# A change to a kernel

A Trainium2 kernel in Tile for eight cores. Each change is traced through the code before it is run; then its result is given, and at the end why.

## The inputs

From the reference program:

~~~python
kernel_name = 'mk_xattn_seq_d2_seqx_r4_6cfafa'
~~~

The reference program's inputs, by name, type and shape, before any split over the cores:

~~~text
x: bfloat16 [16, 256, 512]
ctx_2048: bfloat16 [16, 256, 512]
mask_1x1xSxS2_fc1: bfloat16 [1, 1, 256, 256]
mask_Bx1xSxS2_ff1: bfloat16 [16, 1, 256, 256]
L0_xattn_ln1_s: bfloat16 [512]
L0_xattn_ln1_b: bfloat16 [512]
L0_xattn_w_qkv: bfloat16 [512, 1536]
L0_xattn_b_qkv: bfloat16 [1536]
L0_xattn_w_ao: bfloat16 [512, 512]
L0_xattn_b_ao: bfloat16 [512]
L0_xattn_ln2_s: bfloat16 [512]
L0_xattn_ln2_b: bfloat16 [512]
L0_xattn_w_q: bfloat16 [512, 512]
L0_xattn_b_q: bfloat16 [512]
L0_xattn_w_kv: bfloat16 [512, 1024]
L0_xattn_b_kv: bfloat16 [1024]
L0_xattn_w_co: bfloat16 [512, 512]
L0_xattn_b_co: bfloat16 [512]
L0_xattn_ln3_s: bfloat16 [512]
L0_xattn_ln3_b: bfloat16 [512]
L0_xattn_w1: bfloat16 [512, 2048]
L0_xattn_b1: bfloat16 [2048]
L0_xattn_w2: bfloat16 [2048, 512]
L0_xattn_b2: bfloat16 [512]
L1_xattn_theta_w: bfloat16 [128, 256]
L1_xattn_theta_b: bfloat16 [128]
L1_xattn_phi_w: bfloat16 [128, 256]
L1_xattn_phi_b: bfloat16 [128]
L1_xattn_g_w: bfloat16 [128, 256]
L1_xattn_g_b: bfloat16 [128]
L1_xattn_w_w: bfloat16 [256, 128]
L1_xattn_w_b: bfloat16 [256]
L1_xattn_bn_gamma: bfloat16 [256]
L1_xattn_bn_beta: bfloat16 [256]
L1_xattn_bn_mean: bfloat16 [256]
L1_xattn_bn_var: bfloat16 [256]
~~~

## The kernel

This version passes the check below.

~~~python
import concourse.bass as bass
import concourse.tile as tile
from concourse import mybir
from concourse.masks import make_identity
F32 = mybir.dt.float32
BF = mybir.dt.bfloat16
AF = mybir.ActivationFunctionType
OP = mybir.AluOpType
CORES = ("core_a", "core_b", "hbm")
EPS = 1e-5
SHIFT = 20.0
SCALE = 1.0 / (32.0 ** 0.5)
ROWS = [
    ("L0_xattn_ln1_s", 4), ("L0_xattn_ln1_b", 4), ("L0_xattn_b_qkv", 12),
    ("L0_xattn_ln2_s", 4), ("L0_xattn_ln2_b", 4), ("L0_xattn_b_q", 4), ("L0_xattn_b_kv", 8),
    ("L0_xattn_ln3_s", 4), ("L0_xattn_ln3_b", 4), ("L0_xattn_b1", 16),
    ("L1_xattn_theta_b", 1), ("L1_xattn_w_b", 2), ("L1_xattn_bn_gamma", 2),
    ("L1_xattn_bn_beta", 2), ("L1_xattn_bn_mean", 2), ("L1_xattn_bn_var", 2),
]
def input_shard_spec():
    return {
        "x": (CORES, None, None),
        "ctx_2048": (CORES, None, None),
        "mask_Bx1xSxS2_ff1": (CORES, None, None, None),
    }
def kernel(tc, ins, outs):
    nc = tc.nc
    out = outs[0]
    g = {k.replace("L0_xattn_", "").replace("L1_xattn_", "l1_"): v for k, v in ins.items()}
    with tc.sbuf_pool(name="const", bufs=1) as C, tc.sbuf_pool(name="big", bufs=1) as BIG, tc.sbuf_pool(name="work", bufs=2) as W, \
            tc.psum_pool(name="ps_sc", bufs=2) as PSC, tc.psum_pool(name="ps_cx", bufs=1) as PCX, tc.psum_pool(name="ps_dn", bufs=1) as PDN, \
            tc.psum_pool(name="ps_pj", bufs=2) as PPJ:
        def pj(dt=F32, w=512):
            return PPJ.tile([128, w], dt, name="pj", tag="pj")
        nc.scalar.preload_act_table_set("natural_log_exp_and_others")
        x_sb = C.tile([128, 4, 512], BF, name="x_sb")
        xv = ins["x"].rearrange("b (t p) h -> p b t h", p=128)
        for b in range(2):
            nc.sync.dma_start(out=x_sb[:, 2 * b:2 * b + 2, :], in_=xv[:, b])
        rofs = {}
        rows = []
        for gi_, names in enumerate((ROWS[:3], ROWS[3:])):
            rt = C.tile([128, 128], BF, name=f"rows{gi_}")
            nc.gpsimd.memset(rt[:], 0.0)
            r = 0
            for nm, n in names:
                rofs[nm.replace("L0_xattn_", "").replace("L1_xattn_", "l1_")] = (gi_, r)
                if gi_ == 0:
                    nc.scalar.dma_start(out=rt[r:r + n, :], in_=ins[nm].rearrange("(j p) -> j p", p=128))
                r += n
            rows.append(rt)
        def kview(nm):
            return g[nm].rearrange("(k p) n -> p k n", p=128)
        w_qkv = BIG.tile([128, 4, 1536], BF, name="w_qkv", tag="b0")
        for c in range(3):
            nc.sync.dma_start(out=w_qkv[:, :, c * 512:(c + 1) * 512], in_=kview("w_qkv")[:, :, c * 512:(c + 1) * 512])
        m1_nat = C.tile([128, 2, 256], BF, name="m1_nat")
        nc.sync.dma_start(out=m1_nat[:], in_=ins["mask_1x1xSxS2_fc1"].rearrange("a b (t p) k -> p (a b t) k", p=128))
        for nm, n in ROWS[3:]:
            gi_, r = rofs[nm.replace("L0_xattn_", "").replace("L1_xattn_", "l1_")]
            nc.sync.dma_start(out=rows[1][r:r + n, :], in_=ins[nm].rearrange("(j p) -> j p", p=128))
        c_sb = C.tile([128, 4, 512], BF, name="c_sb")
        nc.sync.dma_start(out=c_sb[:], in_=ins["ctx_2048"].rearrange("b (t p) h -> p (b t) h", p=128))
        wA = BIG.tile([128, 4, 2048], BF, name="wA", tag="b1")
        w_kv, w_ao, w_q = wA[:, :, 0:1024], wA[:, :, 1024:1536], wA[:, :, 1536:2048]
        nc.sync.dma_start(out=w_kv, in_=kview("w_kv"))
        nc.sync.dma_start(out=w_ao, in_=kview("w_ao"))
        bc = {}
        for nm, n in (("b_ao", 512), ("b_co", 512), ("b2", 512)):
            t = C.tile([128, n], BF, name="bc_" + nm)
            nc.sync.dma_start(out=t[:], in_=g[nm].rearrange("(a n) -> a n", a=1).broadcast_to([128, n]))
            bc[nm] = t
        mB_nat = C.tile([128, 4, 256], BF, name="mB_nat")
        nc.sync.dma_start(out=mB_nat[:], in_=ins["mask_Bx1xSxS2_ff1"].rearrange("a b (t p) k -> p (a b t) k", p=128))
        nc.sync.dma_start(out=w_q, in_=kview("w_q"))
        w_co = C.tile([128, 4, 512], BF, name="w_co")
        nc.sync.dma_start(out=w_co[:], in_=kview("w_co"))
        bpg = C.tile([128, 256], BF, name="bpg")
        nc.sync.dma_start(out=bpg[:, 0:128], in_=g["l1_phi_b"].rearrange("(a n) -> a n", a=1).broadcast_to([128, 128]))
        nc.sync.dma_start(out=bpg[:, 128:256], in_=g["l1_g_b"].rearrange("(a n) -> a n", a=1).broadcast_to([128, 128]))
        pgw = C.tile([128, 2, 256], BF, name="pgw")
        nc.sync.dma_start(out=pgw[:, 0, :], in_=g["l1_phi_w"][:, :])
        nc.sync.dma_start(out=pgw[:, 1, :], in_=g["l1_g_w"][:, :])
        th_w = C.tile([128, 256], BF, name="th_w")
        nc.sync.dma_start(out=th_w[:], in_=g["l1_theta_w"][:, :])
        ww = C.tile([128, 2, 128], BF, name="ww")
        nc.sync.dma_start(out=ww[:], in_=g["l1_w_w"].rearrange("(t p) c -> p t c", p=128))
        w1 = C.tile([128, 4, 2048], BF, name="w1")
        for c in range(2):
            nc.sync.dma_start(out=w1[:, :, c * 1024:(c + 1) * 1024], in_=kview("w1")[:, :, c * 1024:(c + 1) * 1024])
        w2 = C.tile([128, 16, 512], BF, name="w2")
        for c in range(2):
            nc.sync.dma_start(out=w2[:, c * 8:(c + 1) * 8, :], in_=kview("w2")[:, c * 8:(c + 1) * 8, :])
        ident = C.tile([128, 128], BF, name="ident")
        make_identity(nc, ident[:])
        ones128 = C.tile([128, 128], BF, name="ones128")
        nc.vector.memset(ones128[:], 1.0)
        epsc = C.tile([128, 1], F32, name="epsc")
        nc.vector.memset(epsc[:], EPS)
        vts = [C.tile([128, 128], F32, name=f"vt{i}") for i in range(2)]
        def load_vt(i):
            ps = pj(BF, 1024)
            nc.tensor.transpose(ps[:, 0:128], rows[i][:], ident[:])
            nc.vector.tensor_copy(vts[i][:], ps[:, 0:128])
        def vcol(nm, j=0, n=1):
            gi, o = rofs[nm]
            return vts[gi][:, o + j:o + j + n]
        def ln_stats(src, tiles):
            n = len(tiles)
            st = W.tile([128, n, 6], F32, name="ln_st", tag="st")
            mv = W.tile([128, n, 2], F32, name="ln_mv", tag="mv")
            rs = W.tile([128, n, 1], F32, name="ln_rs", tag="rs")
            for i, t in enumerate(tiles):
                nc.vector.bn_stats(st[:, i, :], src[:, t, :])
                nc.vector.bn_aggr(mv[:, i, :], st[:, i, :])
            nc.scalar.activation(rs[:], mv[:, :, 1:2], AF.Ln, bias=epsc[:, 0:1])
            nc.scalar.activation(rs[:], rs[:], AF.Exp, scale=-0.5)
            return mv, rs
        def ln_apply(src, tiles, mvrs):
            mv, rs = mvrs
            xn = W.tile([128, len(tiles), 512], BF, name="ln_xn", tag="xn")
            for i, t in enumerate(tiles):
                nc.vector.tensor_scalar(xn[:, i, :], src[:, t, :], mv[:, i, 0:1], rs[:, i, :],
                                        op0=OP.subtract, op1=OP.mult)
            return xn
        def ln_T(xn, dst, tok0, s_nm, b_nm):
            ps = pj(BF, 1024)
            for j in range(4):
                for i in range(2):
                    o = j * 256 + i * 128
                    nc.tensor.transpose(ps[:, o:o + 128], xn[:, i, j * 128:(j + 1) * 128], ident[:])
            for j in range(4):
                nc.vector.tensor_scalar(dst[:, j, tok0:tok0 + 256], ps[:, j * 256:(j + 1) * 256],
                                        vcol(s_nm, j), vcol(b_nm, j), op0=OP.mult, op1=OP.add)
        xT = W.tile([128, 4, 512], BF, name="xT", tag="xT")
        sts = [ln_stats(x_sb, [2 * b, 2 * b + 1]) for b in range(2)]
        xns = [ln_apply(x_sb, [2 * b, 2 * b + 1], sts[b]) for b in range(2)]
        load_vt(0)
        for b in range(2):
            ln_T(xns[b], xT, b * 256, "ln1_s", "ln1_b")
        mT_self = C.tile([128, 2, 256], BF, name="mT_self")
        mT_x = C.tile([128, 2, 2, 256], BF, name="mT_x")
        def mask_T(nat, t0, dst):
            ps = pj(BF, 1024)
            for kt in range(2):
                for qt in range(2):
                    nc.tensor.transpose(ps[:, kt * 256 + qt * 128:kt * 256 + qt * 128 + 128],
                                        nat[:, t0 + qt, kt * 128:(kt + 1) * 128], ident[:])
            nc.vector.tensor_copy(dst, ps[:, 0:512].rearrange("p (k q) -> p k q", k=2))
        qT = C.tile([128, 4, 512], BF, name="qT")
        kT = C.tile([128, 4, 512], BF, name="kT")
        v = C.tile([128, 4, 512], BF, name="v")
        q2T = C.tile([128, 4, 512], BF, name="q2T")
        k2T = C.tile([128, 4, 512], BF, name="k2T")
        v2 = C.tile([128, 4, 512], BF, name="v2")
        def projT(dst, m, w, c0, src, t0, n, bias, eng):
            ps = pj()
            for k in range(4):
                nc.tensor.matmul(ps[:, 0:n], lhsT=w[:, k, c0:c0 + 128], rhs=src[:, k, t0:t0 + n],
                                 start=(k == 0), stop=(k == 3))
            if eng == "act":
                nc.scalar.activation(dst[:, m, t0:t0 + n], ps[:, 0:n], AF.Identity, bias=bias)
            else:
                nc.vector.tensor_scalar(dst[:, m, t0:t0 + n], ps[:, 0:n], bias, None, op0=OP.add)
        def projN(dst, tt, w, c0, src, eng):
            ps = pj()
            for k in range(4):
                nc.tensor.matmul(ps[:], lhsT=src[:, k, tt * 128:(tt + 1) * 128], rhs=w[:, k, c0:c0 + 512],
                                 start=(k == 0), stop=(k == 3))
            if eng == "act":
                nc.scalar.activation(dst[:, tt, :], ps[:], AF.Copy)
            else:
                nc.vector.tensor_copy(dst[:, tt, :], ps[:])
        chk = C.tile([128, 8], F32, name="chk")
        shift = C.tile([128, 1], F32, name="shift")
        nc.vector.memset(shift[:], -SHIFT)
        onehot = C.tile([128, 4, 32], BF, name="onehot")
        nc.vector.memset(onehot[:], 0.0)
        nc.vector.memset(onehot[:, 0, :], 1.0)
        nc.vector.memset(onehot[:, 0, 1:4], 0.0)
        for j in range(1, 4):
            nc.vector.memset(onehot[:, j, j:j + 1], 1.0)
        sel = C.tile([128, 4, 128], BF, name="sel")
        for j in range(4):
            nc.vector.tensor_copy(sel[:, j, :].rearrange("p (h d) -> p h d", h=4),
                                  ident[:].rearrange("p (h d) -> p h d", h=4)[:, :, j:j + 1].broadcast_to([128, 4, 32]))
        cnt = {"u": 0, "g": 0}
        pend = []
        def flush():
            todo, pend[:] = list(pend), []
            for f in todo:
                f()
        def attn(b, q, k, vv, mT, ctxT):
            num = W.tile([128, 4, 256], F32, name="num", tag="num")
            den = PDN.tile([128, 512], F32, name="den", tag="den")
            def pv(hg, P):
                cx = PCX.tile([128, 512], F32, name="cx", tag="cx")
                for kt in range(2):
                    for h in range(4):
                        nc.tensor.matmul(cx[32 * h:32 * h + 32, 0:256],
                                         lhsT=vv[:, b * 2 + kt, hg * 128 + h * 32:hg * 128 + h * 32 + 32],
                                         rhs=P[:, h, kt, :], start=(kt == 0), stop=(kt == 1),
                                         tile_position=(0, 32 * h))
                for kt in range(2):
                    for h in range(4):
                        nc.tensor.matmul(den[32 * h:32 * h + 32, 0:256], lhsT=onehot[:, hg, :],
                                         rhs=P[:, h, kt, :], start=(hg == 0 and kt == 0),
                                         stop=(hg == 3 and kt == 1), tile_position=(0, 32 * h))
                nc.scalar.activation(num[:, hg, :], cx[:, 0:256], AF.Copy)
                if hg == 3:
                    pend.append(fin1)
            def fin1():
                gi = cnt["g"]
                cnt["g"] += 1
                rc = W.tile([128, 256], F32, name="rc", tag="rc")
                nc.vector.reciprocal(rc[:], den[:, 0:256])
                rcb = W.tile([128, 256], BF, name="rcb", tag="rcb")
                nc.scalar.activation(rcb[:], rc[:], AF.Copy, accum_out=chk[:, 2 * gi:2 * gi + 1])
                junk = W.tile([128, 256], BF, name="junk", tag="junk")
                nc.scalar.activation(junk[:], den[:, 0:256], AF.Copy, accum_out=chk[:, 2 * gi + 1:2 * gi + 2])
                pend.append(lambda: fin2(rcb))
            def fin2(rcb):
                for h2 in range(2):
                    ps = pj()
                    for j in range(2):
                        nc.tensor.matmul(ps[:, j * 256:(j + 1) * 256], lhsT=sel[:, 2 * h2 + j, :], rhs=rcb[:],
                                         start=True, stop=True)
                    nc.vector.tensor_tensor(ctxT[:, 2 * h2:2 * h2 + 2, b * 256:(b + 1) * 256],
                                            ps[:].rearrange("p (j q) -> p j q", j=2), num[:, 2 * h2:2 * h2 + 2, :],
                                            op=OP.mult)
            for hg in range(4):
                P = W.tile([128, 4, 2, 256], BF, name="P", tag="P", bufs=3)
                for pr in range(2):
                    sc = PSC.tile([128, 2, 512], F32, name="sc", tag="sc")
                    for kt in range(2):
                        for i in range(2):
                            h0 = 32 * (2 * pr + i)
                            nc.tensor.matmul(sc[:, i, kt * 256:(kt + 1) * 256],
                                             lhsT=k[h0:h0 + 32, hg, b * 256 + kt * 128:b * 256 + kt * 128 + 128],
                                             rhs=q[h0:h0 + 32, hg, b * 256:b * 256 + 256],
                                             start=True, stop=True)
                    u = cnt["u"]
                    cnt["u"] += 1
                    Pv = P[:, 2 * pr:2 * pr + 2, :, :].rearrange("p h k q -> p h (k q)")
                    nc.scalar.activation(Pv, sc[:], AF.Exp, scale=SCALE, bias=shift[:, 0:1])
                    yield
                    mb = mT.rearrange("p (o k) q -> p o (k q)", o=1).broadcast_to([128, 2, 512])
                    nc.vector.tensor_tensor(Pv, Pv, mb, op=OP.mult)
                    flush()
                pend.append(lambda hg=hg, P=P: pv(hg, P))
        def weave(main, slots):
            slots = list(slots)
            for i, _ in enumerate(main):
                for f in (slots[i] if i < len(slots) else []):
                    f[1]()
            for sl in slots[i + 1:]:
                for f in sl:
                    f[1]()
        def fold_bias(w, bname, voff, out_bc):
            br = W.tile([128, 4, 128], BF, name="br", tag="br")
            for k in range(4):
                nc.gpsimd.tensor_scalar(br[:, k, :], ones128[:], vcol(voff[0], voff[1] + k), None, op0=OP.mult)
            ps = pj()
            for k in range(4):
                nc.tensor.matmul(ps[:], lhsT=br[:, k, :], rhs=w[:, k, :], start=(k == 0), stop=(k == 3))
            nc.vector.tensor_tensor(out_bc[:], ps[:], bc[bname][:], op=OP.add)
        ctxT = C.tile([128, 4, 512], BF, name="ctxT")
        ctx2T = C.tile([128, 4, 512], BF, name="ctx2T")
        bao = C.tile([128, 512], BF, name="bao")
        bco = C.tile([128, 512], BF, name="bco")
        x1 = C.tile([128, 4, 512], BF, name="x1")
        x1T = W.tile([128, 4, 512], BF, name="x1T", tag="xT")
        x2T = W.tile([128, 4, 512], BF, name="x2T", tag="xT")
        cT = C.tile([128, 4, 512], BF, name="cT")
        def out_proj_tt(src, w, res, dst, tt):
            ps = pj()
            for k in range(4):
                nc.tensor.matmul(ps[:], lhsT=src[:, k, tt * 128:(tt + 1) * 128], rhs=w[:, k, :],
                                 start=(k == 0), stop=(k == 3))
            nc.vector.tensor_tensor(dst[:, tt, :], ps[:], res[:, tt, :], op=OP.add)
        def add_bias(dst, src, bcast, b):
            nc.gpsimd.tensor_tensor(dst[:, 2 * b:2 * b + 2, :], src[:, 2 * b:2 * b + 2, :],
                                    bcast[:].rearrange("p (o n) -> p o n", o=1).broadcast_to([128, 2, 512]), op=OP.add)
        def post_chain(b, src, w, res, dst, xT_, s_nm, b_nm, bcast):
            st = {}
            tl = [2 * b, 2 * b + 1]
            def norm():
                st["x"] = ln_apply(dst, tl, st["s"])
                add_bias(dst, dst, bcast, b)
            return [
                (520, lambda: out_proj_tt(src, w, res, dst, tl[0])),
                (520, lambda: out_proj_tt(src, w, res, dst, tl[1])),
                (0, lambda: st.__setitem__("s", ln_stats(dst, tl))),
                (0, norm),
                (900, lambda: ln_T(st["x"], xT_, b * 256, s_nm, b_nm)),
            ]
        def proj_list(ms, *args):
            return [(130 * 4 * args[5] // 256, lambda m=m: projT(args[0], m, args[1], args[2] + m * 128, args[3], args[4], args[5],
                                                       vcol(args[6], args[7] + m), args[8])) for m in ms]
        def cT_part(j0):
            ps = pj(BF, 1024)
            for jj in range(2):
                for t in range(4):
                    nc.tensor.transpose(ps[:, jj * 512 + t * 128:jj * 512 + t * 128 + 128],
                                        c_sb[:, t, (j0 + jj) * 128:(j0 + jj + 1) * 128], ident[:])
            nc.vector.tensor_copy(cT[:, j0:j0 + 2, :], ps[:].rearrange("p (j t) -> p j t", j=2))
        hT = C.tile([128, 16, 512], BF, name="hT")
        def mlp1(b):
            t0 = b * 256
            for f in range(16):
                ps = pj()
                for k in range(4):
                    nc.tensor.matmul(ps[:, 0:256], lhsT=w1[:, k, f * 128:(f + 1) * 128], rhs=x2T[:, k, t0:t0 + 256],
                                     start=(k == 0), stop=(k == 3))
                nc.scalar.activation(hT[:, f, t0:t0 + 256], ps[:, 0:256], AF.Gelu_apprx_tanh, bias=vcol("b1", f))
                yield
        def mlp2(b, n0=0, n=512):
            for tt in (2 * b, 2 * b + 1):
                ps = pj()
                for f in range(16):
                    nc.tensor.matmul(ps[:, 0:n], lhsT=hT[:, f, tt * 128:(tt + 1) * 128], rhs=w2[:, f, n0:n0 + n],
                                     start=(f == 0), stop=(f == 15))
                nc.vector.tensor_tensor(x1[:, tt, n0:n0 + n], ps[:, 0:n], x1[:, tt, n0:n0 + n], op=OP.add)
        pgT = C.tile([128, 2, 256], BF, name="pgT")
        wwT = C.tile([128, 256], BF, name="wwT")
        bns = C.tile([128, 2], F32, name="bns")
        cst = C.tile([128, 2], F32, name="cst")
        thb = C.tile([128, 1], BF, name="thb")
        AT = C.tile([128, 2, 2, 256], BF, name="AT")
        ob = C.tile([128, 2, 2], F32, name="ob")
        def l1_weights():
            ps = pj(BF, 1024)
            for ct in range(2):
                for w in range(2):
                    nc.tensor.transpose(ps[:, ct * 256 + w * 128:ct * 256 + w * 128 + 128],
                                        pgw[:, w, ct * 128:(ct + 1) * 128], ident[:])
            nc.vector.tensor_copy(pgT[:], ps[:, 0:512].rearrange("p (c o) -> p c o", c=2))
            nc.scalar.activation(bns[:], vcol("l1_bn_var", 0, 2), AF.Ln, bias=epsc[:, 0:1])
            nc.scalar.activation(bns[:], bns[:], AF.Exp, scale=-0.5)
            nc.vector.tensor_tensor(bns[:], bns[:], vcol("l1_bn_gamma", 0, 2), op=OP.mult)
            nc.vector.tensor_tensor(cst[:], vcol("l1_w_b", 0, 2), vcol("l1_bn_mean", 0, 2), op=OP.subtract)
            nc.vector.tensor_tensor(cst[:], cst[:], bns[:], op=OP.mult)
            nc.vector.tensor_tensor(cst[:], cst[:], vcol("l1_bn_beta", 0, 2), op=OP.add)
            nc.vector.tensor_copy(thb[:], vcol("l1_theta_b"))
            wws = C.tile([128, 2, 128], BF, name="wws")
            for t in range(2):
                nc.vector.tensor_scalar(wws[:, t, :], ww[:, t, :], bns[:, t:t + 1], None, op0=OP.mult)
            ps = pj(BF, 1024)
            for t in range(2):
                nc.tensor.transpose(ps[:, t * 128:(t + 1) * 128], wws[:, t, :], ident[:])
            nc.vector.tensor_copy(wwT[:], ps[:, 0:256])
        def l1_ctx(b):
            st = {}
            def pgm(m2):
                if m2 == 0:
                    st["pg"] = W.tile([128, 4, 256], BF, name="pg", tag="pg")
                pg = st["pg"]
                ps = pj()
                for mm in range(2):
                    m = m2 * 2 + mm
                    for ct in range(2):
                        nc.tensor.matmul(ps[:, mm * 256:(mm + 1) * 256],
                                         lhsT=c_sb[:, 2 * b + ct, m * 128:(m + 1) * 128], rhs=pgT[:, ct, :],
                                         start=(ct == 0), stop=(ct == 1))
                nc.vector.tensor_tensor(pg[:, m2 * 2:m2 * 2 + 2, :], ps[:].rearrange("p (m o) -> p m o", m=2),
                                        bpg[:].rearrange("p (a o) -> p a o", a=1).broadcast_to([128, 2, 256]), op=OP.add)
            def mt():
                pg = st["pg"]
                ps = pj()
                for m in range(4):
                    nc.tensor.matmul(ps[:, 0:128], lhsT=pg[:, m, 128:256], rhs=pg[:, m, 0:128],
                                     start=(m == 0), stop=(m == 3))
                st["MT"] = W.tile([128, 128], BF, name="MT", tag="MT")
                nc.vector.tensor_scalar(st["MT"][:], ps[:, 0:128], 1.0 / 512.0, None, op0=OP.mult)
            def uu():
                ps = pj()
                nc.tensor.matmul(ps[:, 0:256], lhsT=st["MT"][:], rhs=wwT[:], start=True, stop=True)
                st["U"] = W.tile([128, 256], BF, name="U", tag="U")
                nc.vector.tensor_copy(st["U"][:], ps[:, 0:256])
            def at():
                U = st["U"]
                ps = pj()
                for t in range(2):
                    nc.tensor.matmul(ps[:, t * 256:(t + 1) * 256], lhsT=th_w[:, t * 128:(t + 1) * 128], rhs=U[:],
                                     start=True, stop=True)
                nc.vector.tensor_copy(AT[:, b, :, :], ps[:].rearrange("p (t o) -> p t o", t=2))
                ps = pj()
                for t in range(2):
                    nc.tensor.matmul(ps[:, t:t + 1], lhsT=U[:, t * 128:(t + 1) * 128], rhs=thb[:], start=True, stop=True)
                nc.vector.tensor_tensor(ob[:, b, :], ps[:, 0:2], cst[:], op=OP.add)
            return [(520, lambda: pgm(0)), (520, lambda: pgm(1)), (250, mt), (130, uu), (350, at)]
        ev = [None]
        def final(b, n0, n):
            if n0 == 0:
                ev[0] = BIG.tile([128, 512 // n, 8, 2, n], BF, name=f"every{b}", tag=f"b{b}")
            every = ev[0][:, n0 // n]
            y = W.tile([128, 2, n], BF, name="y", tag="y")
            for t in range(2):
                ps = pj()
                for ct in range(2):
                    nc.tensor.matmul(ps[:, 0:n], lhsT=AT[:, b, ct, t * 128:(t + 1) * 128], rhs=x1[:, 2 * b + ct, n0:n0 + n],
                                     start=(ct == 0), stop=(ct == 1))
                nc.vector.scalar_tensor_tensor(y[:, t, :], ps[:, 0:n], ob[:, b, t:t + 1], x1[:, 2 * b + t, n0:n0 + n],
                                               op0=OP.add, op1=OP.add)
            with tc.collective(replica_groups=[list(range(8))], shared_outs=[every], sems=1) as cc:
                (recv,) = cc.sems
                cc.remote_dma_broadcast_einops(every.rearrange("p r t n -> p r (t n)"),
                                               y[:].rearrange("p t n -> p (t n)"),
                                               remote_sem=recv, repeat="R p f -> S p R f")
                cc.wait_inc(recv, 16, acquire=[every])
            ov = out.rearrange("(r b) (t p) n -> b r t p n", b=2, p=128)[b]
            for rr in range(8):
                nc.sync.dma_start(out=ov[rr].rearrange("t p n -> p t n")[:, :, n0:n0 + n], in_=every[:, rr, :, :])
        def pT(dst, m, c0, bias, eng):
            return (1040, lambda: projT(dst, m, w_qkv, c0 + m * 128, xT, 0, 512, bias, eng))
        def pN(dst, tt, w, c0, src, eng):
            return (1040, lambda: projN(dst, tt, w, c0, src, eng))
        ET = mybir.EngineType
        with tc.manual_schedule(engines={ET.PE, ET.Activation, ET.DVE, ET.Pool}):
            qk = []
            for m in range(4):
                qk.append(pT(qT, m, 0, vcol("b_qkv", m), "act"))
                qk.append(pT(kT, m, 512, vcol("b_qkv", 4 + m), "dve"))
            vs = [pN(v, tt, w_qkv, 1024, xT, "act" if tt % 2 else "dve") for tt in range(4)]
            for f in qk[:2]:
                f[1]()
            mask_T(m1_nat, 0, mT_self[:])
            load_vt(1)
            x1T = W.tile([128, 4, 512], BF, name="x1T", tag="xT")
            kv = [(900, lambda: cT_part(0)), (900, lambda: cT_part(2))]
            kv += [(1040, lambda m=m: projT(k2T, m, w_kv, m * 128, cT, 0, 512, vcol("b_kv", m), "act")) for m in range(4)]
            kv += [pN(v2, tt, w_kv, 512, cT, "act" if tt % 2 else "dve") for tt in range(4)]
            def xres(b):
                add_bias(x_sb, x_sb, bao, b)
            Q, K = qk[0::2], qk[1::2]
            weave(attn(0, qT, kT, v, mT_self[:], ctxT),
                  [[Q[1], vs[0]], [K[1], vs[1]], [Q[2]], [K[2]], [Q[3]], [K[3]], [vs[2]], [vs[3]]])
            chA = post_chain(0, ctxT, w_ao, x_sb, x1, x1T, "ln2_s", "ln2_b", bco)
            q2A = [(520, lambda m=m: projT(q2T, m, w_q, m * 128, x1T, 0, 256, vcol("b_q", m), "act")) for m in range(4)]
            fao = (1040, lambda: fold_bias(w_ao, "b_ao", ("b_qkv", 8), bao))
            fco = (1040, lambda: fold_bias(w_co, "b_co", ("b_kv", 4), bco))
            weave(attn(1, qT, kT, v, mT_self[:], ctxT),
                  [[fao, (0, lambda: xres(0)), (0, lambda: xres(1)), kv[0]], [kv[1]], [fco], [chA[0], chA[1], chA[2]],
                   [chA[3], kv[2], kv[3]], [chA[4]], q2A[:2], q2A[2:]])
            for b in range(2):
                mask_T(mB_nat, 2 * b, mT_x[:, b, :, :])
            chB = post_chain(1, ctxT, w_ao, x_sb, x1, x1T, "ln2_s", "ln2_b", bco)
            q2B = [(520, lambda m=m: projT(q2T, m, w_q, m * 128, x1T, 256, 256, vcol("b_q", m), "act")) for m in range(4)]
            l0 = l1_ctx(0)
            l1 = l1_ctx(1)
            weave(attn(0, q2T, k2T, v2, mT_x[:, 0, :, :], ctx2T),
                  [[kv[6]], [kv[7]], [kv[4]], [chB[0], chB[1], chB[2]], [chB[3], kv[5]], [chB[4]], q2B[:2] + [(700, l1_weights)], q2B[2:]])
            x2T = W.tile([128, 4, 512], BF, name="x2T", tag="xT")
            chA = post_chain(0, ctx2T, w_co, x1, x1, x2T, "ln3_s", "ln3_b", bc["b2"])
            weave(attn(1, q2T, k2T, v2, mT_x[:, 1, :, :], ctx2T),
                  [[kv[8]], [kv[9]], [l0[0], l0[1]], [chA[0], chA[1], chA[2]], [chA[3], l0[2], l1[0]], [chA[4], l0[3]],
                   [l1[1], l0[4]], [l1[2], l1[3]]])
            chB = post_chain(1, ctx2T, w_co, x1, x1, x2T, "ln3_s", "ln3_b", bc["b2"])
            m1a = mlp1(0)
            flush()
            l1[4][1]()
            next(m1a)
            flush()
            next(m1a)
            next(m1a)
            flush()
            weave(m1a, [[chB[0]], [], [chB[1]], [], [chB[2]], [chB[3]], [], [], [chB[4]]])
            mlp2(0)
            final(0, 0, 512)
            for _ in mlp1(1):
                pass
            mlp2(1, 0, 256)
            final(1, 0, 256)
            mlp2(1, 256, 256)
            final(1, 256, 256)
~~~

## The check

Each version is built for the chip and then run in the instruction-level simulator with its race detector on. The run must end, and the outputs must be finite and agree with the reference within bounds. A version can fail by a data race, a semaphore race, a deadlock, NaN or inf, wrong values, a read of memory that it has not written, or a refusal by the build. The simulator fills memory that was never written with NaN and refuses most reads of bytes that still belong to an earlier tile. Tile gives a tile its slot at its first write; tiles of one tag take their slots in the order in which the code first writes them, while other ready work may be reordered; a deadlock over slots is found when the kernel is built.

## Change 1, to the kernel above

~~~diff
--- before.py
+++ after.py
@@ -97,6 +97,8 @@
         nc.vector.memset(ones128[:], 1.0)
         epsc = C.tile([128, 1], F32, name="epsc")
         nc.vector.memset(epsc[:], EPS)
+        mhalf = C.tile([128, 2], F32, name="mhalf")
+        nc.gpsimd.memset(mhalf[:], -0.5)
         vts = [C.tile([128, 128], F32, name=f"vt{i}") for i in range(2)]
         def load_vt(i):
             ps = pj(BF, 1024)
@@ -113,8 +115,8 @@
             for i, t in enumerate(tiles):
                 nc.vector.bn_stats(st[:, i, :], src[:, t, :])
                 nc.vector.bn_aggr(mv[:, i, :], st[:, i, :])
-            nc.scalar.activation(rs[:], mv[:, :, 1:2], AF.Ln, bias=epsc[:, 0:1])
-            nc.scalar.activation(rs[:], rs[:], AF.Exp, scale=-0.5)
+            nc.gpsimd.tensor_scalar(rs[:], mv[:, :, 1:2], EPS, None, op0=OP.add)
+            nc.gpsimd.tensor_tensor(rs[:], rs[:], mhalf[:, 0:n].rearrange("p (n o) -> p n o", o=1), op=OP.pow)
             return mv, rs
         def ln_apply(src, tiles, mvrs):
             mv, rs = mvrs
@@ -130,14 +132,16 @@
                     o = j * 256 + i * 128
                     nc.tensor.transpose(ps[:, o:o + 128], xn[:, i, j * 128:(j + 1) * 128], ident[:])
             for j in range(4):
-                nc.vector.tensor_scalar(dst[:, j, tok0:tok0 + 256], ps[:, j * 256:(j + 1) * 256],
-                                        vcol(s_nm, j), vcol(b_nm, j), op0=OP.mult, op1=OP.add)
+                if j % 2:
+                    nc.scalar.activation(dst[:, j, tok0:tok0 + 256], ps[:, j * 256:(j + 1) * 256], AF.Identity,
+                                         scale=vcol(s_nm, j), bias=vcol(b_nm, j))
+                else:
+                    nc.vector.tensor_scalar(dst[:, j, tok0:tok0 + 256], ps[:, j * 256:(j + 1) * 256],
+                                            vcol(s_nm, j), vcol(b_nm, j), op0=OP.mult, op1=OP.add)
         xT = W.tile([128, 4, 512], BF, name="xT", tag="xT")
-        sts = [ln_stats(x_sb, [2 * b, 2 * b + 1]) for b in range(2)]
-        xns = [ln_apply(x_sb, [2 * b, 2 * b + 1], sts[b]) for b in range(2)]
         load_vt(0)
         for b in range(2):
-            ln_T(xns[b], xT, b * 256, "ln1_s", "ln1_b")
+            ln_T(ln_apply(x_sb, [2 * b, 2 * b + 1], ln_stats(x_sb, [2 * b, 2 * b + 1])), xT, b * 256, "ln1_s", "ln1_b")
         mT_self = C.tile([128, 2, 256], BF, name="mT_self")
         mT_x = C.tile([128, 2, 2, 256], BF, name="mT_x")
         def mask_T(nat, t0, dst):
@@ -185,9 +189,9 @@
             nc.vector.tensor_copy(sel[:, j, :].rearrange("p (h d) -> p h d", h=4),
                                   ident[:].rearrange("p (h d) -> p h d", h=4)[:, :, j:j + 1].broadcast_to([128, 4, 32]))
         cnt = {"u": 0, "g": 0}
-        pend = []
-        def flush():
-            todo, pend[:] = list(pend), []
+        pend, pend2 = [], []
+        def flush(lst):
+            todo, lst[:] = list(lst), []
             for f in todo:
                 f()
         def attn(b, q, k, vv, mT, ctxT):
@@ -208,7 +212,7 @@
                                          stop=(hg == 3 and kt == 1), tile_position=(0, 32 * h))
                 nc.scalar.activation(num[:, hg, :], cx[:, 0:256], AF.Copy)
                 if hg == 3:
-                    pend.append(fin1)
+                    fin1()
             def fin1():
                 gi = cnt["g"]
                 cnt["g"] += 1
@@ -218,7 +222,7 @@
                 nc.scalar.activation(rcb[:], rc[:], AF.Copy, accum_out=chk[:, 2 * gi:2 * gi + 1])
                 junk = W.tile([128, 256], BF, name="junk", tag="junk")
                 nc.scalar.activation(junk[:], den[:, 0:256], AF.Copy, accum_out=chk[:, 2 * gi + 1:2 * gi + 2])
-                pend.append(lambda: fin2(rcb))
+                pend2.append(lambda: fin2(rcb))
             def fin2(rcb):
                 for h2 in range(2):
                     ps = pj()
@@ -230,36 +234,34 @@
                                             op=OP.mult)
             for hg in range(4):
                 P = W.tile([128, 4, 2, 256], BF, name="P", tag="P", bufs=3)
+                scs = [PSC.tile([128, 2, 512], F32, name="sc", tag="sc") for _ in range(2)]
+                for kt in range(2):
+                    for h in range(4):
+                        nc.tensor.matmul(scs[h // 2][:, h % 2, kt * 256:(kt + 1) * 256],
+                                         lhsT=k[32 * h:32 * h + 32, hg, b * 256 + kt * 128:b * 256 + kt * 128 + 128],
+                                         rhs=q[32 * h:32 * h + 32, hg, b * 256:b * 256 + 256],
+                                         start=True, stop=True)
+                Pv = [P[:, 2 * pr:2 * pr + 2, :, :].rearrange("p h k q -> p h (k q)") for pr in range(2)]
                 for pr in range(2):
-                    sc = PSC.tile([128, 2, 512], F32, name="sc", tag="sc")
-                    for kt in range(2):
-                        for i in range(2):
-                            h0 = 32 * (2 * pr + i)
-                            nc.tensor.matmul(sc[:, i, kt * 256:(kt + 1) * 256],
-                                             lhsT=k[h0:h0 + 32, hg, b * 256 + kt * 128:b * 256 + kt * 128 + 128],
-                                             rhs=q[h0:h0 + 32, hg, b * 256:b * 256 + 256],
-                                             start=True, stop=True)
-                    u = cnt["u"]
-                    cnt["u"] += 1
-                    Pv = P[:, 2 * pr:2 * pr + 2, :, :].rearrange("p h k q -> p h (k q)")
-                    nc.scalar.activation(Pv, sc[:], AF.Exp, scale=SCALE, bias=shift[:, 0:1])
-                    yield
-                    mb = mT.rearrange("p (o k) q -> p o (k q)", o=1).broadcast_to([128, 2, 512])
-                    nc.vector.tensor_tensor(Pv, Pv, mb, op=OP.mult)
-                    flush()
+                    nc.scalar.activation(Pv[pr], scs[pr][:], AF.Exp, scale=SCALE, bias=shift[:, 0:1])
+                flush(pend2)
+                yield "dve"
+                mb = mT.rearrange("p (o k) q -> p o (k q)", o=1).broadcast_to([128, 2, 512])
+                for pr in range(2):
+                    nc.vector.tensor_tensor(Pv[pr], Pv[pr], mb, op=OP.mult)
+                flush(pend)
+                yield "act"
                 pend.append(lambda hg=hg, P=P: pv(hg, P))
         def weave(main, slots):
-            slots = list(slots)
-            for i, _ in enumerate(main):
-                for f in (slots[i] if i < len(slots) else []):
-                    f[1]()
-            for sl in slots[i + 1:]:
-                for f in sl:
-                    f[1]()
-        def fold_bias(w, bname, voff, out_bc):
+            for i, eng in enumerate(main):
+                for f in slots[i]:
+                    f(eng)
+        def make_br(voff):
             br = W.tile([128, 4, 128], BF, name="br", tag="br")
             for k in range(4):
                 nc.gpsimd.tensor_scalar(br[:, k, :], ones128[:], vcol(voff[0], voff[1] + k), None, op0=OP.mult)
+            return br
+        def fold_bias(w, bname, br, out_bc):
             ps = pj()
             for k in range(4):
                 nc.tensor.matmul(ps[:], lhsT=br[:, k, :], rhs=w[:, k, :], start=(k == 0), stop=(k == 3))
@@ -288,15 +290,12 @@
                 st["x"] = ln_apply(dst, tl, st["s"])
                 add_bias(dst, dst, bcast, b)
             return [
-                (520, lambda: out_proj_tt(src, w, res, dst, tl[0])),
-                (520, lambda: out_proj_tt(src, w, res, dst, tl[1])),
-                (0, lambda: st.__setitem__("s", ln_stats(dst, tl))),
-                (0, norm),
-                (900, lambda: ln_T(st["x"], xT_, b * 256, s_nm, b_nm)),
+                lambda e: out_proj_tt(src, w, res, dst, tl[0]),
+                lambda e: out_proj_tt(src, w, res, dst, tl[1]),
+                lambda e: st.__setitem__("s", ln_stats(dst, tl)),
+                lambda e: norm(),
+                lambda e: ln_T(st["x"], xT_, b * 256, s_nm, b_nm),
             ]
-        def proj_list(ms, *args):
-            return [(130 * 4 * args[5] // 256, lambda m=m: projT(args[0], m, args[1], args[2] + m * 128, args[3], args[4], args[5],
-                                                       vcol(args[6], args[7] + m), args[8])) for m in ms]
         def cT_part(j0):
             ps = pj(BF, 1024)
             for jj in range(2):
@@ -388,7 +387,7 @@
                 for t in range(2):
                     nc.tensor.matmul(ps[:, t:t + 1], lhsT=U[:, t * 128:(t + 1) * 128], rhs=thb[:], start=True, stop=True)
                 nc.vector.tensor_tensor(ob[:, b, :], ps[:, 0:2], cst[:], op=OP.add)
-            return [(520, lambda: pgm(0)), (520, lambda: pgm(1)), (250, mt), (130, uu), (350, at)]
+            return [lambda e: pgm(0), lambda e: pgm(1), lambda e: mt(), lambda e: uu(), lambda e: at()]
         ev = [None]
         def final(b, n0, n):
             if n0 == 0:
@@ -411,60 +410,63 @@
             ov = out.rearrange("(r b) (t p) n -> b r t p n", b=2, p=128)[b]
             for rr in range(8):
                 nc.sync.dma_start(out=ov[rr].rearrange("t p n -> p t n")[:, :, n0:n0 + n], in_=every[:, rr, :, :])
-        def pT(dst, m, c0, bias, eng):
-            return (1040, lambda: projT(dst, m, w_qkv, c0 + m * 128, xT, 0, 512, bias, eng))
-        def pN(dst, tt, w, c0, src, eng):
-            return (1040, lambda: projN(dst, tt, w, c0, src, eng))
+        def pT(dst, m, w, c0, src, t0, n, bias):
+            return lambda e: projT(dst, m, w, c0 + m * 128, src, t0, n, bias, e)
+        def pN(dst, tt, w, c0, src):
+            return lambda e: projN(dst, tt, w, c0, src, e)
         ET = mybir.EngineType
         with tc.manual_schedule(engines={ET.PE, ET.Activation, ET.DVE, ET.Pool}):
-            qk = []
-            for m in range(4):
-                qk.append(pT(qT, m, 0, vcol("b_qkv", m), "act"))
-                qk.append(pT(kT, m, 512, vcol("b_qkv", 4 + m), "dve"))
-            vs = [pN(v, tt, w_qkv, 1024, xT, "act" if tt % 2 else "dve") for tt in range(4)]
-            for f in qk[:2]:
-                f[1]()
+            def Q(m, t0=0, n=512):
+                return pT(qT, m, w_qkv, 0, xT, t0, n, vcol("b_qkv", m))
+            def K(m, t0=0, n=512):
+                return pT(kT, m, w_qkv, 512, xT, t0, n, vcol("b_qkv", 4 + m))
+            V = [pN(v, tt, w_qkv, 1024, xT) for tt in range(4)]
+            Q(0, 0, 256)("act")
+            K(0, 0, 256)("dve")
             mask_T(m1_nat, 0, mT_self[:])
             load_vt(1)
+            br_ao, br_co = make_br(("b_qkv", 8)), make_br(("b_kv", 4))
             x1T = W.tile([128, 4, 512], BF, name="x1T", tag="xT")
-            kv = [(900, lambda: cT_part(0)), (900, lambda: cT_part(2))]
-            kv += [(1040, lambda m=m: projT(k2T, m, w_kv, m * 128, cT, 0, 512, vcol("b_kv", m), "act")) for m in range(4)]
-            kv += [pN(v2, tt, w_kv, 512, cT, "act" if tt % 2 else "dve") for tt in range(4)]
-            def xres(b):
-                add_bias(x_sb, x_sb, bao, b)
-            Q, K = qk[0::2], qk[1::2]
+            K2 = [pT(k2T, m, w_kv, 0, cT, 0, 512, vcol("b_kv", m)) for m in range(4)]
+            V2 = [pN(v2, tt, w_kv, 512, cT) for tt in range(4)]
+            cT0, cT2 = (lambda e: cT_part(0)), (lambda e: cT_part(2))
+            def fao(e):
+                fold_bias(w_ao, "b_ao", br_ao, bao)
+                add_bias(x_sb, x_sb, bao, 0)
+                add_bias(x_sb, x_sb, bao, 1)
+            def fco(e):
+                fold_bias(w_co, "b_co", br_co, bco)
+            def mx(b):
+                return lambda e: mask_T(mB_nat, 2 * b, mT_x[:, b, :, :])
             weave(attn(0, qT, kT, v, mT_self[:], ctxT),
-                  [[Q[1], vs[0]], [K[1], vs[1]], [Q[2]], [K[2]], [Q[3]], [K[3]], [vs[2]], [vs[3]]])
+                  [[Q(1), K(1)], [V[0]], [V[1], Q(2)], [K(2)], [Q(3), Q(0, 256, 256)], [K(3)], [V[2], K(0, 256, 256)], [V[3]]])
             chA = post_chain(0, ctxT, w_ao, x_sb, x1, x1T, "ln2_s", "ln2_b", bco)
-            q2A = [(520, lambda m=m: projT(q2T, m, w_q, m * 128, x1T, 0, 256, vcol("b_q", m), "act")) for m in range(4)]
-            fao = (1040, lambda: fold_bias(w_ao, "b_ao", ("b_qkv", 8), bao))
-            fco = (1040, lambda: fold_bias(w_co, "b_co", ("b_kv", 4), bco))
+            q2A = [pT(q2T, m, w_q, 0, x1T, 0, 256, vcol("b_q", m)) for m in range(4)]
             weave(attn(1, qT, kT, v, mT_self[:], ctxT),
-                  [[fao, (0, lambda: xres(0)), (0, lambda: xres(1)), kv[0]], [kv[1]], [fco], [chA[0], chA[1], chA[2]],
-                   [chA[3], kv[2], kv[3]], [chA[4]], q2A[:2], q2A[2:]])
-            for b in range(2):
-                mask_T(mB_nat, 2 * b, mT_x[:, b, :, :])
+                  [[fao, cT0], [cT2, fco], [K2[0]], chA[0:4], [K2[1], mx(0), mx(1)], [chA[4]], [V2[0]], q2A])
             chB = post_chain(1, ctxT, w_ao, x_sb, x1, x1T, "ln2_s", "ln2_b", bco)
-            q2B = [(520, lambda m=m: projT(q2T, m, w_q, m * 128, x1T, 256, 256, vcol("b_q", m), "act")) for m in range(4)]
+            q2B = [pT(q2T, m, w_q, 0, x1T, 256, 256, vcol("b_q", m)) for m in range(4)]
             l0 = l1_ctx(0)
             l1 = l1_ctx(1)
             weave(attn(0, q2T, k2T, v2, mT_x[:, 0, :, :], ctx2T),
-                  [[kv[6]], [kv[7]], [kv[4]], [chB[0], chB[1], chB[2]], [chB[3], kv[5]], [chB[4]], q2B[:2] + [(700, l1_weights)], q2B[2:]])
+                  [[V2[1]], [K2[2]], [K2[3]], chB[0:4], [V2[2], V2[3]], [chB[4]], [lambda e: l1_weights(), l0[0]], q2B])
             x2T = W.tile([128, 4, 512], BF, name="x2T", tag="xT")
             chA = post_chain(0, ctx2T, w_co, x1, x1, x2T, "ln3_s", "ln3_b", bc["b2"])
             weave(attn(1, q2T, k2T, v2, mT_x[:, 1, :, :], ctx2T),
-                  [[kv[8]], [kv[9]], [l0[0], l0[1]], [chA[0], chA[1], chA[2]], [chA[3], l0[2], l1[0]], [chA[4], l0[3]],
-                   [l1[1], l0[4]], [l1[2], l1[3]]])
+                  [[l0[1], l1[0]], [l1[1]], [l0[2], l1[2]], chA[0:4], [l0[3], l1[3], l0[4]], [chA[4]], [l1[4]], []])
             chB = post_chain(1, ctx2T, w_co, x1, x1, x2T, "ln3_s", "ln3_b", bc["b2"])
             m1a = mlp1(0)
-            flush()
-            l1[4][1]()
             next(m1a)
-            flush()
+            flush(pend)
             next(m1a)
             next(m1a)
-            flush()
-            weave(m1a, [[chB[0]], [], [chB[1]], [], [chB[2]], [chB[3]], [], [], [chB[4]]])
+            next(m1a)
+            next(m1a)
+            flush(pend2)
+            mm = {1: chB[0:1], 2: chB[1:4], 7: chB[4:5]}
+            for i, _ in enumerate(m1a):
+                for f in mm.get(i, []):
+                    f("dve")
             mlp2(0)
             final(0, 0, 512)
             for _ in mlp1(1):
~~~

### Trace

1. The hunks in order.
 - `mhalf`: a [128,2] F32 const tile, memset on Pool.
 - `ln_stats`: Ln and Exp on ScalarE become a Pool add of `EPS` and a Pool `OP.pow`, on tags `mv` and `rs`.
 - `ln_T`: odd j moves to ScalarE, reading the same `pj` bank.
 - LN1: the stats, apply and transpose of each half are now nested in one call.
 - `pend` splits into `pend`/`pend2`, and `flush` takes a list. `pv` calls `fin1` directly.
 - `attn`: two `sc` tiles per hg, kt outer and h inner. The yields become "dve" and "act".
 - `weave`, `make_br`/`fold_bias` (tag `br`), `post_chain`, `l1_ctx`, `pT`/`pN`: slot items become callables taking an engine name.
 - The slot tables and the tail loop are rewritten.

2. `mhalf` and the pow. `nc.gpsimd.memset(mhalf[:], -0.5)` is emitted before any `ln_stats` call, and Tile tracks the dependency. Every call has n = 2, so `mhalf[:, 0:n]` rearranges to [128,2,1], matching `rs` [128,n,1] and `mv[:, :, 1:2]`. All operands are F32 in SBUF, so the Trainium skill's ban on GpSimd touching PSUM is respected. The base is variance plus 1e-5, hence positive, and the value equals exp(-0.5·ln(var+eps)). Is pow a legal Pool `tensor_tensor` op? The Trainium skill does not say; this stays a residual risk. Growth is 32 bytes per partition, 8 of them data.

3. `ln_T`. `ps` is [128,1024] BF, which is 2 KiB, one bank. DVE reads j=0 and 2, ScalarE j=1 and 3. Can the two reads collide? The Trainium skill's PSUM page counts even two reads of one bank × quadrant as a collision. Here both engines read one tile, and Tile serializes same-bank pairs of different engines within a tensor, so the order alternates DVE, ACT, DVE, ACT. Both scale and bias are [128,1] F32 columns from `vts`, which ACTIVATE accepts as pointer operands, and a bf16 PSUM read is legal. The output is bf16 in SBUF.

4. LN1 nesting. The order is stats(0), apply(0), ln_T(0), then half 1. `load_vt(0)` precedes both, so `vts[0]` holds ln1_s and ln1_b. Tags `st`, `mv`, `rs` and `xn` have two slots, and each tile is consumed before a third is needed.

5. Score matmuls. `scs[h // 2][:, h % 2, ...]` is a [128,2,512] F32 tile of two banks, so each h owns one of four banks. Can two row tiles share a bank, which queue order alone would not protect? Head h uses rows 32h..32h+31 and always writes its own bank. The kt=1 matmul returns to the bank with the same row tile. Its `start=True` clears bits only, and the kt=0 half is finished data. The next hg reuses the two `sc` slots after both Exps, which were emitted earlier. Banks total 4+1+1+2 = 8, unchanged.

6. Pending lists, by hand. In hg: scores, two Exps, `flush(pend2)`, yield, masks, `flush(pend)`, yield, append pv(hg). So pv(0) runs in hg1 between slots 2 and 3. pv(3) runs in hg0 of the following attn and calls `fin1`, which appends to `pend2`; `fin2` is emitted in that attn's hg1, before slot 2. `den` has one buffer: the next attn's first `den` write is its pv(0) in hg1, after `fin1`'s reads. `cx` is read by the ACT copy before the next pv. `num` and `rcb` have two slots. `P` has three slots with at most two live. Every slot wait therefore points to an instruction earlier in program order, so no cycle appears.

7. Self attention, b=0. hg0 reads qT/kT m=0, tokens 0:256, written by `Q(0, 0, 256)` and `K(0, 0, 256)`. hg1 needs m=1: slot 0. pv(0) needs v tiles 0 and 1: `V[0]` in slot 1, `V[1]` in slot 2, and that flush follows slot 2. hg2: Q(2) slot 2, K(2) slot 3. hg3: Q(3) slot 4, K(3) slot 5. The unwritten halves of m=0 arrive in slots 4 and 6, before b=1's hg0. `V[2]`, `V[3]` arrive in slots 6 and 7.

8. Self attention, b=1. `fao` in slot 0 uses `br_ao`, then adds `bao` into `x_sb`, ahead of chA in slot 3. Both `br` tiles live at once; tag `br` has two slots, and `load_vt(1)` precedes the b_kv columns. cT comes in slots 0 and 1, K2[0] in slot 2. b=0's ctxT is finished by `fin2` before slot 2, so `chA[0:4]` reads full data. `norm` adds `bco`, written by `fco` in slot 1. chA[4] in slot 5 precedes q2A in slot 7. Both masks are in slot 4.

9. Cross attention, b=0. hg0 has q2A and K2[0]; hg1 has K2[1]; hg2 has K2[2] from slot 1; hg3 has K2[3] from slot 2. pv(0) follows slot 2 and has V2[0] and V2[1]. V2[2], V2[3] come in slot 4, for b=1. chB in slot 3 follows `fin2` in hg1. `l1_weights` precedes `l0[0]` in slot 6, so `pgT` is written. q2B in slot 7 follows chB[4] in slot 5.

10. Cross attention, b=1. l0 runs 1, 2, 3, 4 over slots 0, 2, 4, 4; l1 runs 0 to 4 over slots 0, 1, 2, 4, 6. Tags `pg`, `MT` and `U` hold two each. x2T takes xT's slot, whose last reader was `V[3]`. chA[4] in slot 5 writes x2T 0:256 before `mlp1(0)`. All eight slot lists exist, so `slots[i]` never overruns.

11. Tail. One `next`, `flush(pend)` runs pv(3) and `fin1`; four more, then `flush(pend2)` runs `fin2`. Eleven trips remain, i = 0..10; keys 1, 2 and 7 all fire, so chB is complete before `mlp1(1)` and `mlp2(1, ...)`. `cnt["g"]` reaches 4, so chk columns go up to 7 of 8. No argument-less `flush()` or tuple item is left.

12. Weighing. No ordering, slot or coverage fault survives. The riskiest new access is the split m=0 projection, closed by `K(0, 256, 256)` in slot 6 and `Q(0, 256, 256)` in slot 4. The one thing left open is builder acceptance of pow on Pool. The forecast is a pass.

Verdict before the run: it passes the check (chance of passing: 83 in 100).

### Result

The version passed the check.

## Why change 1 passed

A near version read memory that it had not written, or went out of bounds:

~~~text
concourse.bass_interp.WorkerFailure: Worker process crashed during simulation: 1 (exit code 1), 2 (exit code 1), 3 (exit code 1), 4 (exit code 1), 5 (exit code 1), 6 (exit code 1), 7 (exit code 1), 8 (exit code 1)
Worker 1 raised RuntimeError: Attempt to read data for sbuf tensor x2T_1046 (id: 99) accessed memory that's potentially conflicting with
- xT_190 (line 141, id: 30)
(The other workers' errors are in this exception's `raised`, and on stderr.)
~~~

From that version to this one:

~~~diff
--- before.py
+++ after.py
@@ -464,5 +464,5 @@
             next(m1a)
             flush(pend2)
-            mm = {6: chB[0:1], 7: chB[1:4], 12: chB[4:5]}
+            mm = {1: chB[0:1], 2: chB[1:4], 7: chB[4:5]}
             for i, _ in enumerate(m1a):
                 for f in mm.get(i, []):
~~~

The place where the near version broke is the tail loop. `mlp1` has 16 trips. One `next`, `flush(pend)`, then four more use five, so `enumerate(m1a)` yields i = 0 to 10: eleven items. `mm = {1: chB[0:1], 2: chB[1:4], 7: chB[4:5]}` therefore fires all its keys.

The near version differed only in that line, with keys 6, 7 and 12. Index 12 never comes, so `chB[4]`, the `ln_T` that writes `x2T[:, j, 256:512]`, was never emitted. `mlp1(1)` then read `x2T[:, k, 256:512]`. Since `xT`, `x1T` and `x2T` share tag "xT" in the two-slot pool `W`, `x2T` took the slot of `xT`, and those bytes still belonged to the old `xT`; hence "Attempt to read data for sbuf tensor x2T_1046 ... potentially conflicting with - xT_190". Half 0 had been written by `chA[4]`.

The deciding rule, from the code, is that a work item keyed at or beyond the number of trips left is silently dropped: `mm.get(i, [])` reports nothing, and no later line emits the leftovers, as the removed `for sl in slots[i + 1:]` in `weave` did. With key 7, the write precedes `mlp1(1)` in program order and Tile orders the read after it.

The trace in hindsight. Step 11 decided it: "Eleven trips remain, i = 0..10; keys 1, 2 and 7 all fire", recounted as 16 − 5 = 11. The slots in steps 7 to 10 agree with the printed tables.

Step 12's "The riskiest new access is the split m=0 projection" is a judgement that the near run does not support: that run broke at the tail's keyed write of x2T's second half, which step 11 had already closed.

The doubt left by step 2, pow on Pool, is settled for the build and simulator only; no chip run is shown.

To carry over. When a change hands leftover work to a loop through a dictionary of trip indices, count the trips left after every earlier `next` and check that the largest key is below that count, above all when the work writes half of a tile read later.
